# Attention stage: four-slot softmax-sum ring with a looser accumulate wait, and single-buffered denominator and output staging

A Trainium2 kernel in raw Bass, reviewed for correctness before it was run.

## The reference

~~~python
import numpy as np
import jax
import jax.numpy as jnp
def _softmax(x, axis=-1):
    return jax.nn.softmax(x, axis=axis)
def _gelu(x):
    return jax.nn.gelu(x, approximate=True)
def _silu(x):
    return jax.nn.silu(x)
def _sigmoid(x):
    return jax.nn.sigmoid(x)
def _layernorm(x, axis=-1, eps=1e-05):
    m = jnp.mean(x, axis=axis, keepdims=True)
    v = jnp.var(x, axis=axis, keepdims=True)
    return (x - m) / jnp.sqrt(v + eps)
def _scatter_add(tgt, idx, src, axis=0):
    return tgt.at[idx].add(src)
def _segment_sum(src, seg, n):
    return jax.ops.segment_sum(src, seg, n)
kernel_name = 'mk_cond_seq_d2_seqx_r2_78c132'
def setup_inputs(seed: int=0):
    np.random.seed(seed)
    _w = jnp.asarray
    def _rec_inputs():
        import jax
        import jax.numpy as jnp
        _rk = jax.random.key(seed)
        x = 7.22e-05 + 1 * jax.random.normal(jax.random.fold_in(_rk, 1), (4, 1024, 512), jnp.float32)
        _lenS = 1024 - jax.random.randint(jax.random.fold_in(_rk, 7), (4,), 0, max(1, 1024 // 4) + 1, jnp.int32)
        _lenS2 = 1024 - jax.random.randint(jax.random.fold_in(_rk, 8), (4,), 0, max(1, 1024 // 4) + 1, jnp.int32)
        cond_1024 = 0.0061147 + 1.02565 * jax.random.normal(jax.random.fold_in(_rk, 11), (4, 512), jnp.float32)
        return (x, cond_1024)
    x, cond_1024 = _rec_inputs()
    def _L0_cond_setup():
        import jax, jax.numpy as jnp
        import numpy as np
        DIM = 512
        FF_MULT = 2
        EPS = 1e-06
        def _ln(x):
            mu = jnp.mean(x, axis=-1, keepdims=True)
            var = jnp.mean(jnp.square(x - mu), axis=-1, keepdims=True)
            return (x - mu) * jax.lax.rsqrt(var + EPS)
        key = jax.random.key(seed)
        ks = jax.random.split(key, 12)
        b, n, d = (4, 1024, DIM)
        h = FF_MULT * d
        s = lambda fan_in: 1.0 / np.sqrt(fan_in)
        return {'x': jax.random.normal(ks[0], (b, n, d), jnp.float32), 't': jax.random.normal(ks[1], (b, d), jnp.float32), 'ada_w': jax.random.normal(ks[2], (d, 6 * d), jnp.float32) * s(d), 'ada_b': jnp.zeros((6 * d,), jnp.float32), 'ssm_w1': jax.random.normal(ks[3], (d, d), jnp.float32) * s(d), 'ssm_b1': jnp.zeros((d,), jnp.float32), 'ssm_w2': jax.random.normal(ks[4], (d, d), jnp.float32) * s(d), 'ssm_b2': jnp.zeros((d,), jnp.float32), 'ff_w1': jax.random.normal(ks[5], (d, h), jnp.float32) * s(d), 'ff_b1': jnp.zeros((h,), jnp.float32), 'ff_w2': jax.random.normal(ks[6], (h, d), jnp.float32) * s(h), 'ff_b2': jnp.zeros((d,), jnp.float32)}
    _L0_cond_all = _L0_cond_setup()
    _L0_cond_in = {k: v for k, v in _L0_cond_all.items() if k in ('ada_w', 'ada_b', 'ssm_w1', 'ssm_b1', 'ssm_w2', 'ssm_b2', 'ff_w1', 'ff_b1', 'ff_w2', 'ff_b2')}
    del _L0_cond_all
    def _L1_cond_setup():
        import jax, jax.numpy as jnp
        import numpy as np
        EPS = 1e-05
        def _sln(h, w, ln_g, ln_b, Wg, bg, Wb, bb):
            mu = jnp.mean(h, axis=-1, keepdims=True)
            var = jnp.mean((h - mu) ** 2, axis=-1, keepdims=True)
            ln = (h - mu) / jnp.sqrt(var + EPS) * ln_g + ln_b
            gamma = (w @ Wg.T + bg)[:, None, :]
            beta = (w @ Wb.T + bb)[:, None, :]
            return gamma * ln + beta
        key = jax.random.key(seed)
        ks = jax.random.split(key, 20)
        B, N, D = (4, 512, 512)
        F = 4 * D
        s = lambda fan: 1.0 / np.sqrt(fan)
        inp = {'hidden': jax.random.normal(ks[0], (B, N, D), jnp.float32), 'w': jax.random.normal(ks[1], (B, D), jnp.float32), 'ln_g': jnp.ones((D,), jnp.float32), 'ln_b': jnp.zeros((D,), jnp.float32), 'Wg': jax.random.normal(ks[2], (D, D), jnp.float32) * s(D), 'bg': jnp.zeros((D,), jnp.float32), 'Wb': jax.random.normal(ks[3], (D, D), jnp.float32) * s(D), 'bb': jnp.zeros((D,), jnp.float32), 'Wqkv': jax.random.normal(ks[4], (3 * D, D), jnp.float32) * s(D), 'bqkv': jnp.zeros((3 * D,), jnp.float32), 'Wp': jax.random.normal(ks[5], (D, D), jnp.float32) * s(D), 'bp': jnp.zeros((D,), jnp.float32), 'W1': jax.random.normal(ks[6], (F, D), jnp.float32) * s(D), 'b1': jnp.zeros((F,), jnp.float32), 'W2': jax.random.normal(ks[7], (D, F), jnp.float32) * s(F), 'b2': jnp.zeros((D,), jnp.float32), 'num_heads': 16}
        return inp
    _L1_cond_all = _L1_cond_setup()
    _L1_cond_in = {k: v for k, v in _L1_cond_all.items() if k in ('ln_g', 'ln_b', 'Wg', 'bg', 'Wb', 'bb', 'Wqkv', 'bqkv', 'Wp', 'bp', 'W1', 'b1', 'W2', 'b2')}
    del _L1_cond_all
    return {'x': x, 'cond_1024': cond_1024, 'L0_cond_ada_w': _L0_cond_in['ada_w'], 'L0_cond_ada_b': _L0_cond_in['ada_b'], 'L0_cond_ssm_w1': _L0_cond_in['ssm_w1'], 'L0_cond_ssm_b1': _L0_cond_in['ssm_b1'], 'L0_cond_ssm_w2': _L0_cond_in['ssm_w2'], 'L0_cond_ssm_b2': _L0_cond_in['ssm_b2'], 'L0_cond_ff_w1': _L0_cond_in['ff_w1'], 'L0_cond_ff_b1': _L0_cond_in['ff_b1'], 'L0_cond_ff_w2': _L0_cond_in['ff_w2'], 'L0_cond_ff_b2': _L0_cond_in['ff_b2'], 'L1_cond_ln_g': _L1_cond_in['ln_g'], 'L1_cond_ln_b': _L1_cond_in['ln_b'], 'L1_cond_Wg': _L1_cond_in['Wg'], 'L1_cond_bg': _L1_cond_in['bg'], 'L1_cond_Wb': _L1_cond_in['Wb'], 'L1_cond_bb': _L1_cond_in['bb'], 'L1_cond_Wqkv': _L1_cond_in['Wqkv'], 'L1_cond_bqkv': _L1_cond_in['bqkv'], 'L1_cond_Wp': _L1_cond_in['Wp'], 'L1_cond_bp': _L1_cond_in['bp'], 'L1_cond_W1': _L1_cond_in['W1'], 'L1_cond_b1': _L1_cond_in['b1'], 'L1_cond_W2': _L1_cond_in['W2'], 'L1_cond_b2': _L1_cond_in['b2']}
def reference(x, cond_1024, L0_cond_ada_w, L0_cond_ada_b, L0_cond_ssm_w1, L0_cond_ssm_b1, L0_cond_ssm_w2, L0_cond_ssm_b2, L0_cond_ff_w1, L0_cond_ff_b1, L0_cond_ff_w2, L0_cond_ff_b2, L1_cond_ln_g, L1_cond_ln_b, L1_cond_Wg, L1_cond_bg, L1_cond_Wb, L1_cond_bb, L1_cond_Wqkv, L1_cond_bqkv, L1_cond_Wp, L1_cond_bp, L1_cond_W1, L1_cond_b1, L1_cond_W2, L1_cond_b2):
    import jax
    import jax.numpy as jnp
    def _L0_cond_ref(x, t, ada_w, ada_b, ssm_w1, ssm_b1, ssm_w2, ssm_b2, ff_w1, ff_b1, ff_w2, ff_b2):
        import jax, jax.numpy as jnp
        import numpy as np
        DIM = 512
        FF_MULT = 2
        EPS = 1e-06
        def _ln(x):
            mu = jnp.mean(x, axis=-1, keepdims=True)
            var = jnp.mean(jnp.square(x - mu), axis=-1, keepdims=True)
            return (x - mu) * jax.lax.rsqrt(var + EPS)
        emb = jnp.dot(jax.nn.silu(t), ada_w) + ada_b
        shift_msa, scale_msa, gate_msa, shift_mlp, scale_mlp, gate_mlp = jnp.split(emb, 6, axis=-1)
        norm = _ln(x) * (1.0 + scale_msa[:, None]) + shift_msa[:, None]
        h = jax.nn.gelu(jnp.dot(norm, ssm_w1) + ssm_b1, approximate=False)
        ssm_out = jnp.dot(h, ssm_w2) + ssm_b2
        x = x + gate_msa[:, None] * ssm_out
        norm2 = _ln(x) * (1.0 + scale_mlp[:, None]) + shift_mlp[:, None]
        hf = jax.nn.gelu(jnp.dot(norm2, ff_w1) + ff_b1, approximate=True)
        ff_out = jnp.dot(hf, ff_w2) + ff_b2
        x = x + gate_mlp[:, None] * ff_out
        return x
    def _L1_cond_ref(hidden, w, ln_g, ln_b, Wg, bg, Wb, bb, Wqkv, bqkv, Wp, bp, W1, b1, W2, b2, num_heads):
        import jax, jax.numpy as jnp
        import numpy as np
        EPS = 1e-05
        def _sln(h, w, ln_g, ln_b, Wg, bg, Wb, bb):
            mu = jnp.mean(h, axis=-1, keepdims=True)
            var = jnp.mean((h - mu) ** 2, axis=-1, keepdims=True)
            ln = (h - mu) / jnp.sqrt(var + EPS) * ln_g + ln_b
            gamma = (w @ Wg.T + bg)[:, None, :]
            beta = (w @ Wb.T + bb)[:, None, :]
            return gamma * ln + beta
        B, N, D = hidden.shape
        hd = D // num_heads
        h = _sln(hidden, w, ln_g, ln_b, Wg, bg, Wb, bb)
        qkv = (h @ Wqkv.T + bqkv).reshape(B, N, num_heads, hd, 3)
        q = jnp.moveaxis(qkv[..., 0], 2, 1)
        k = jnp.moveaxis(qkv[..., 1], 2, 1)
        v = jnp.moveaxis(qkv[..., 2], 2, 1)
        energy = jnp.einsum('bhqd,bhkd->bhqk', q, k)
        att = jax.nn.softmax(energy, axis=-1) / D ** 0.5
        out = jnp.einsum('bhqk,bhkd->bhqd', att, v)
        out = jnp.moveaxis(out, 1, 2).reshape(B, N, D)
        out = out @ Wp.T + bp
        h1 = out + hidden
        h2 = _sln(h1, w, ln_g, ln_b, Wg, bg, Wb, bb)
        return h2 + h1
    x = _L0_cond_ref(x, cond_1024, L0_cond_ada_w, L0_cond_ada_b, L0_cond_ssm_w1, L0_cond_ssm_b1, L0_cond_ssm_w2, L0_cond_ssm_b2, L0_cond_ff_w1, L0_cond_ff_b1, L0_cond_ff_w2, L0_cond_ff_b2)
    x = _L1_cond_ref(x, cond_1024, L1_cond_ln_g, L1_cond_ln_b, L1_cond_Wg, L1_cond_bg, L1_cond_Wb, L1_cond_bb, L1_cond_Wqkv, L1_cond_bqkv, L1_cond_Wp, L1_cond_bp, L1_cond_W1, L1_cond_b1, L1_cond_W2, L1_cond_b2, 16)
    return x
_drawn_inputs = setup_inputs
def setup_inputs(seed=0):
    import zlib
    import numpy as np
    out = dict(_drawn_inputs(seed))
    spreads = {'L0_cond_ada_b': (0.0, 0.1),
     'L0_cond_ssm_b1': (0.0, 0.1),
     'L0_cond_ssm_b2': (0.0, 0.1),
     'L0_cond_ff_b1': (0.0, 0.1),
     'L0_cond_ff_b2': (0.0, 0.1),
     'L1_cond_ln_g': (1.0, 0.2),
     'L1_cond_ln_b': (0.0, 0.1),
     'L1_cond_bg': (0.0, 0.1),
     'L1_cond_bb': (0.0, 0.1),
     'L1_cond_bqkv': (0.0, 0.8),
     'L1_cond_bp': (0.0, 0.1),
     'L1_cond_b1': (0.0, 0.1),
     'L1_cond_b2': (0.0, 0.1)}
    factors = {}
    for name, (base, spread) in spreads.items():
        noise = np.random.default_rng([zlib.crc32(name.encode()), seed]).standard_normal(out[name].shape)
        drawn = base * np.exp(spread * noise) if base else spread * noise
        out[name] = jnp.asarray(drawn.astype(out[name].dtype))
    for name, factor in factors.items():
        out[name] = (out[name] * factor).astype(out[name].dtype)
    return out
~~~

## The kernel before

This version passed the check below.

Parts that the change does not touch are left out, as marked.

~~~python
from contextlib import ExitStack
from itertools import islice
import concourse.bass as bass
from concourse import mybir
P = 128
B, N, D = 4, 1024, 512
T = B * N
FF = 2 * D
H, HD = 16, 32
KT = D // P
FT = FF // P
CH = 512
NCH = T // CH
TT = CH // P
G = B * KT
HG = P // HD
KC = N // P
QH = N // CH
RING = 3
STACK_LOADS = 9
A_RING = 4
UNITS = HG * TT
LEAD = 6
FIRST_MAXIMA = 8 * LEAD
# ... lines 25 to 27 left out
ALU = mybir.AluOpType
ACT = mybir.ActivationFunctionType
AX = mybir.AxisListType
SHIFT_MSA, SCALE_MSA, GATE_MSA, SHIFT_MLP, SCALE_MLP, GATE_MLP, GAMMA, BETA, SLN_S, SLN_T, BIAS_MSA, BIAS_MLP = range(12)
ROW_ORDER = (SHIFT_MSA, SCALE_MSA, GATE_MSA, SHIFT_MLP, SCALE_MLP)
LATE_ROWS = (GATE_MLP, GAMMA, BETA)
TURNED = (SCALE_MSA, SHIFT_MSA, SCALE_MLP, SHIFT_MLP, SLN_S, SLN_T)
SPREAD = (GATE_MLP, GATE_MSA, SLN_S, SLN_T, BIAS_MLP, BIAS_MSA)
C_B1, C_FB1, C_BQ, C_BK = 0, KT, KT + FT, KT + FT + KT
NCOL = KT + FT + 2 * KT
R_B2, R_FB2, R_BV, R_BP = range(4)
HI, LO = 0, 1
TERMS = ((HI, HI), (HI, LO), (LO, HI))
# ... lines 41 to 52 left out
def early(nc, *specs):
    with ExitStack() as ctx:
        return [ctx.enter_context(nc.sbuf_tensor(*spec)) for spec in specs]
def load_stack_keys(eng, sh, ks, g, slot, rows=range(3)):
    for row in rows:
        src = sh.qk_d[1, (HI, LO, HI)[row], g].rearrange("(j d) n -> d j n", d=HD)
        eng.dma_start(ks[HD * row:HD * (row + 1), slot].bitcast(F32), src).then_inc(sh.stack_loaded[slot], 16)
def load_stack_queries(eng, sh, qs, g, slot, half, rows=range(3)):
    for row in rows:
        src = sh.qk_d[0, (HI, HI, LO)[row], g, :, half * CH:(half + 1) * CH].rearrange("(j d) n -> d j n", d=HD)
        eng.dma_start(qs[HD * row:HD * (row + 1), slot, half].bitcast(F32), src).then_inc(sh.stack_loaded[slot], 16)
def load_stack(eng, sh, qs, ks, g, slot):
    load_stack_keys(eng, sh, ks, g, slot)
    for half in range(QH):
        load_stack_queries(eng, sh, qs, g, slot, half)
def load_attended(eng, sh, s, parts=range(KT)):
    for k in parts:
        eng.dma_start(sh.projection_a[s % A_RING][:, k].bitcast(F32),
                      sh.at_d[KT * (s // QH) + k, s % QH]).then_inc(sh.a_loaded[s % A_RING], 16)
def load_residual(eng, sh, s):
    eng.dma_start(sh.projection_x[s % A_RING], sh.x2_d[s * CH:(s + 1) * CH].rearrange("(t p) d -> p t d", p=P)).then_inc(sh.x_loaded[s % A_RING], 16)
# ... lines 74 to 95 left out
def setup_stage(nc, sh, x_in, cond_t, ada_w, row_bias, colpack, neg_mask, ident_in, weights):
    with ExitStack() as ctx:
        def sb(name, shape, dt=F32):
            return ctx.enter_context(nc.sbuf_tensor(name, shape, dt))
        def sem(name):
            return ctx.enter_context(nc.semaphore(name))
        NROWS = len(ROW_ORDER)
# ... lines 103 to 130 left out
        ROW_BANKS = 3
# ... lines 132 to 147 left out
        def _(act):
# ... lines 149 to 157 left out
            act.wait_ge(raw_loaded[0], 16)
            nc.scalar.copy(sh.w0[:, HI, 0, :], sh.w0_raw[:, LO, 0, :]).then_inc(w_hi, 1)
            act.wait_ge(mod_ready, 1)
            act.wait_ge(sh.turned1, TT)
# ... lines 162 to 167 left out
            act.wait_ge(raw_loaded[1], 16)
            nc.scalar.copy(sh.w0[:, HI, 1, :], sh.w0_raw[:, LO, 1, :]).then_inc(w_hi, 1)
        @block.tensor
        def _(pe):
# ... lines 172 to 200 left out
        def _(dve):
# ... lines 202 to 233 left out
            for t in range(TT):
                nc.vector.tensor_scalar(sh.xn1[:, t, :], sh.xa[:, t, :], mv[:, t, 0:1], rstd[:, t:t + 1],
                                        ALU.subtract, ALU.mult).then_inc(xn_ready, 1)
            finish_row(GATE_MSA)
            dve.wait_ge(rows_ready, GATE_MSA + 1)
            nc.vector.tensor_tensor(rows[:, NROWS, :], rows[:, NROWS, :], rows[:, GATE_MSA, :], ALU.mult).then_inc(bias_gated, 1)
            low_weight(0)
            hi_part(0)
# ... lines 242 to 249 left out
        def _(pool):
# ... lines 251 to 262 left out
            for k in range(KT):
                pool.wait_ge(sh.gt_hi, k + 1)
                nc.gpsimd.tensor_tensor(nt[:, LO, k, :], gt[:, k % 2, :], nt[:, HI, k, :].bitcast(F32), ALU.subtract).then_inc(sh.gt_lo, 1)
            pool.wait_ge(rows_stored, 32)
            pool.wait_ge(mod_ready, 2)
            pool.wait_ge(w_lo, 2)
def l0_stage(nc, sh, x_in, ada_w, wg_t, wb_t, row_bias, lngb, weights, wqkv):
    with ExitStack() as ctx:
        def sb(name, shape, dt=F32):
            return ctx.enter_context(nc.sbuf_tensor(name, shape, dt))
        def sem(name):
            return ctx.enter_context(nc.semaphore(name))
# ... lines 275 to 279 left out
        with nc.sbuf_tensor("l0_hf_raw", [P, 4, KT, D], F32) as raw:
# ... lines 281 to 283 left out
        LATE_BIAS = 3
# ... lines 285 to 325 left out
        PER = 4 + KT + KT + FT
# ... lines 327 to 490 left out
        def _(act):
            def slot_free(u):
                return [] if isinstance(u, int) and u < 2 else [(gt_hi, u - 1), (gt_lo, u - 1)]
            def affine(which, s, prev, b, half):
                for k in range(KT):
                    wait_apart(act, sh.act_passed, [(turned[which], TT * (s + 1))] + slot_free(uses(*prev) + k))
                    nc.scalar.activation(gt[:, k % 2, :], half[k][:], ACT.Identity,
                                         bias=sh.mod[:, 2 * which + 1, k, bass.ds(b, 1)],
                                         scale=sh.mod[:, 2 * which, k, bass.ds(b, 1)]).then_inc(gt_full, 1)
            def gelu(func, done, s, at, ms, col, halves):
                for n, m in enumerate(ms):
                    act.wait_ge(done, len(ms) * s + n + 1)
# ... lines 503 to 506 left out
            def step(s, parity, b, b_next, last):
                lo, hi = banks(parity, 0), banks(parity, 1)
                gelu(ACT.Gelu, l1_done, s, U_L1, range(KT), C_B1, lo)
                if isinstance(s, int) and s == 0:
                    for n in range(2, 6):
                        act.wait_ge(ff_loaded[n - 2], 16)
                        nc.scalar.copy(sh.w0[:, HI, n, :], sh.w0_raw[:, LO, n, :]).then_inc(ff_hi, 1)
                affine(1, s, (s, U_T2), b, hi)
                if not last:
# ... lines 516 to 523 left out
            for c in range(3):
                act.wait_ge(qkv_loaded[c], 16)
                nc.scalar.copy(sh.w0[:, HI, c, :], sh.w0_raw[:, LO, c, :]).then_inc(qkv_hi, 1)
        @block.vector
        def _(dve):
# ... lines 529 to 539 left out
            def ln_apply(which, s, src, dst=None):
                dst = xn[which] if dst is None else dst
                dve.wait_ge(rstd_ready[which], s + which)
                for t in range(TT):
                    if which == 1 and not (isinstance(s, int) and s == 0):
                        dve.wait_ge(turned[which], TT * (s - 1) + t + 1)
                    nc.vector.tensor_scalar(dst[:, t, :], src[:, t, :], mv[:, which, t, 0:1], rstd[:, which, t:t + 1],
                                            ALU.subtract, ALU.mult).then_inc(xn_ready[which], 1)
            def residual(which, s, half, src, dst, done, ready):
                for t in range(TT):
                    dve.wait_ge(done, TT * s + t + 1)
                    dve.wait_ge(biased[which], TT * s + t + 1)
                    nc.vector.tensor_tensor(half[t][:], half[t][:], gate[:, which, :], ALU.mult).then_inc(gated[which], 1)
                    dve.wait_ge(gated[which], TT * s + t + 1)
                    nc.vector.tensor_tensor(dst[:, t, :], half[t][:], src[:, t, :], ALU.add).then_inc(ready, 1)
# ... lines 555 to 601 left out
        def _(pool):
            def lo_parts(u0, n, dst):
                for i in range(n):
                    pool.wait_ge(gt_hi, u0 + i + 1)
                    nc.gpsimd.tensor_tensor(dst[:, LO, i, :], gt[:, i % 2, :], dst[:, HI, i, :].bitcast(F32),
                                            ALU.subtract).then_inc(gt_lo, 1)
            def inv_std(which, s, eps=0):
                s = s - (1 - which)
# ... lines 610 to 624 left out
            def finish_late_rows():
                gate_mlp, gamma, beta, bias = (rows[:, n] for n in range(4))
                pool.wait_ge(late_ready, len(LATE_ROWS))
                pool.dma_start(sh.rows_d[SPREAD.index(GATE_MLP)], gate_mlp).then_inc(late_stored, 16)
                nc.gpsimd.tensor_tensor(bias, bias, gate_mlp, ALU.mult).then_inc(late_step, 1)
                nc.gpsimd.tensor_tensor(sln[:, 2], gamma, sln[:, 0], ALU.mult).then_inc(late_step, 1)
                nc.gpsimd.tensor_tensor(sln[:, 3], gamma, sln[:, 1], ALU.mult).then_inc(late_step, 1)
                pool.wait_ge(late_step, 1)
                pool.dma_start(sh.rows_d[SPREAD.index(BIAS_MLP)], bias).then_inc(late_stored, 16)
# ... lines 634 to 669 left out
def qkv_stage(nc, sh):
    with ExitStack() as ctx:
        def sb(name, shape, dt=F32):
            return ctx.enter_context(nc.sbuf_tensor(name, shape, dt))
        def sem(name):
            return ctx.enter_context(nc.semaphore(name))
        NM = 2 * KT
# ... lines 677 to 844 left out
        def _(dve):
            def norm(s, slot, loads):
# ... lines 847 to 853 left out
                for t in range(TT):
                    dve.wait_ge(turned, TT * (s - 1) + t + 1)
                    nc.vector.tensor_scalar(xn[:, t, :], x[slot][:, t, :], mv[:, t, 0:1], rstd[:, t:t + 1],
                                            ALU.subtract, ALU.mult).then_inc(xn_ready, 1)
            def hi_parts(s, parity):
                for k in range(KT):
# ... lines 860 to 865 left out
            def negate_first():
# ... lines 867 to 869 left out
                dve.wait_ge(sh.maxima_joined, 1)
                nc.vector.tensor_scalar(sh.neg_t[:, HI].bitcast(F32R), joined, -1.0, None, ALU.mult).then_inc(sh.negt_hi, 1)
                dve.wait_ge(sh.negt_hi, 1)
                nc.vector.scalar_tensor_tensor(sh.neg_t[:, LO], joined, -1.0, sh.neg_t[:, HI], ALU.mult, ALU.subtract).then_inc(sh.negt_taken, 1)
            def step(s, parity, loads):
                maxima = iter(range(FIRST_MAXIMA))
                if loads is not None:
                    norm(s + 1, 1 - parity, loads)
                for m in range(NM):
# ... lines 879 to 882 left out
                    nc.vector.scalar_tensor_tensor(qk[:, m, LO, :], ps[m][:], sh.cols[:, C_BQ + m:C_BQ + m + 1],
                                                   qk[:, m, HI, :].bitcast(F32), ALU.add, ALU.subtract).then_inc(qk_lo, 1)
                if loads is not None:
                    hi_parts(s + 1, 1 - parity)
# ... lines 887 to 914 left out
        def _(pool):
# ... lines 916 to 920 left out
            def lo_parts(s, parity):
                for k in range(KT):
                    pool.wait_ge(gt_hi, KT * s + k + 1)
                    nc.gpsimd.tensor_tensor(nt[:, parity, LO, k, :], gt[:, k, :],
                                            nt[:, parity, HI, k, :].bitcast(F32), ALU.subtract).then_inc(gt_lo, 1)
            lo_parts(0, 0)
            inv_std(1)
# ... lines 928 to 933 left out
def attention_stage(nc, sh, wp_t):
    with ExitStack() as ctx:
        def sb(name, shape, dt=F32):
            return ctx.enter_context(nc.sbuf_tensor(name, shape, dt))
        def sem(name):
            return ctx.enter_context(nc.semaphore(name))
        STEPS = QH * KC
        PAIRS = STEPS // 2
        SWITCH = PAIRS - LEAD
        TURN = (SWITCH + PAIRS // 2, SWITCH)
        QUADS = PAIRS // 2
        LAG = 3
        SPAN = PAIRS // QH
        FRONT = ("M", "E") * 5 + ("E", "M") * 3
        PARTS = 2
        DC = CH // PARTS
        ROWS = P // HG
        DW = CH // ROWS
        x01, a23, a01, x23, sh.style = early(nc, *PROJECTION_TILES)
        sh.projection_a = [a01[:, 0], a01[:, 1], a23[:, 0], a23[:, 1]]
        sh.projection_x = [x01[:, 0], x01[:, 1], x23[:, 0], x23[:, 1]]
        sb("at_stacks_place", [P, 2 * RING * HG * N])
        qs, ks = sh.early_qs, sh.early_ks
        v = sb("at_v", [P, RING, KC, P])
        probs = sb("at_probs", [P, 4, HG, CH])
        sums = sb("at_sums", [P, 3, HG, CH])
        av_sb = sb("at_av_sb", [P, QH, CH])
        den_sb = sb("at_den_sb", [P, QH, CH])
        rden = sb("at_rden", [P, QH, CH])
        den_c = sb("at_den_c", [P, QH, DW])
        rden_c = sb("at_rden_c", [P, QH, DW])
        out = sb("at_out", [P, QH, 2, CH], F32R)
        mrow, neg_t = sh.mrow, sh.neg_t
        ones_col = sb("at_ones_col", [P, HD])
        wp_raw = sh.wp_raw
        stack_loaded = sh.stack_loaded
        negm_loaded, e_done, max_done = sh.negm_loaded, sh.e_done, sh.max_done
        mrow_turned, maxima_joined = sh.mrow_turned, sh.maxima_joined
        negt_hi, negt_taken = sh.negt_hi, sh.negt_taken
        ones_ready, ones_col_ready = sem("at_ones_ready"), sem("at_ones_col_ready")
        et_done, exp_done = sem("at_et_done"), sem("at_exp_done")
        av_done, av_taken = sem("at_av_done"), sem("at_av_taken")
        pair_ready, quad_ready = sem("at_pair_ready"), sem("at_quad_ready")
        den_done, den_taken = sem("at_den_done"), sem("at_den_taken")
        den_spread = [sem(f"at_den_spread{i}") for i in range(QH)]
        rden_ready = sem("at_rden_ready")
        rden_stored = [sem(f"at_rden_stored{i}") for i in range(QH)]
        rden_loaded = [sem(f"at_rden_loaded{i}") for i in range(QH)]
        last_hi = sem("at_last_hi")
        prod_ready, out_hi, out_ready = sem("at_prod_ready"), sem("at_out_hi"), sem("at_out_ready")
        wp_loaded, wp_split, wp_lo = sem("at_wp_loaded"), sem("at_wp_split"), sem("at_wp_lo")
        out_free = sh.out_free
        et, em = sh.ps[0:3], sh.ps[3:6]
        av_ps, den_ps = sh.ps[6], sh.ps[7]
        SOFTMAX_SCALE = float(D) ** -0.5
        LOADS = 16 * (STACK_LOADS + 1)
        def halves(g, h):
            return QH * g + h + 1
        def groups(eng, group):
# ... lines 993 to 1009 left out
        def _(sp):
            def load_part(g, slot, part):
                if QUADS * (g - 2) + part > 0:
                    sp.wait_ge(quad_ready, 16 * (QUADS * (g - 2) + part))
                if part == 0:
                    if g > 2:
# ... lines 1016 to 1025 left out
            def load_projection(g, part):
                sp.wait_ge(quad_ready, 16 * (QUADS * g + part))
                if part == 0:
                    sp.wait_ge(av_done, STEPS * g)
                    for half in range(QH):
                        sp.wait_ge(out_free[half], 16 * (KT + 1))
                    load_attended(sp, sh, 0, range(2))
                if part == 1:
# ... lines 1034 to 1041 left out
                    load_style(sp, sh, 1)
            def load_v(g, slot):
                sp.dma_start(v[:, slot], sh.v_d[g]).then_inc(stack_loaded[slot], 16)
            def place_neg(g, slot, half):
                sp.wait_ge(negt_taken, halves(g, half))
                for part in range(2):
                    dst = qs[96 + part:97 + part, slot, half].bitcast(F32).rearrange("o j (c q) -> o (j c) q", q=P)
                    sp.dma_start(dst, neg_t[:, part]).then_inc(negm_loaded, 16)
            def spread_den(g, half):
                sp.wait_ge(den_taken, halves(g, half))
                if not (isinstance(g, int) and g == 0):
                    sp.sem_inc(sh.sp_passed, 1)
                    sp.wait_ge(rden_ready, halves(g, half) - 2)
                sp.sem_inc(sh.sp_passed, 1)
                sp.dma_start(den_c[:, half],
                             den_sb[0:P:HD, half].rearrange("j (r c) -> j r c", c=DW)).then_inc(den_spread[half], 16)
            def widen_rden(g, half):
                first = isinstance(g, int) and g == 0
                sp.wait_ge(rden_ready, halves(g, half))
                if not first:
                    sp.sem_inc(sh.sp_passed, 1)
                    sp.wait_ge(rden_loaded[half], 16 * HG * g)
                sp.sem_inc(sh.sp_passed, 1)
                sp.dma_start(sh.rden_d[half].rearrange("j (r c) -> (j r) c", c=DW), rden_c[:, half]).then_inc(rden_stored[half], 16)
                sp.wait_ge(rden_stored[half], 16 * (g + 1))
                if not first:
                    sp.sem_inc(sh.sp_passed, 1)
                    sp.wait_ge(out_hi, halves(g, half) - 2)
                sp.sem_inc(sh.sp_passed, 1)
                for j in range(HG):
                    sp.dma_start(rden[HD * j:HD * (j + 1), half],
                                 sh.rden_d[half, j].partition_broadcast(HD)).then_inc(rden_loaded[half], 16)
            def store(g, half):
                sp.wait_ge(out_ready, halves(g, half))
                sp.dma_start(sh.at_d[g, half], out[:, half].bitcast(F32)).then_inc(out_free[half], 16)
            def group(g, slot, nth=None, first=False, load=True, with_next=True):
                def fetch(part):
                    if not with_next:
                        load_projection(g, part)
                    elif load:
                        load_part(g + 2, (slot + 2) % RING, part)
                fetch(0)
                if not first:
                    spread_den(g - 1, 1)
                    store(g - 1, 0)
                place_neg(g, slot, 1)
                if not first:
                    widen_rden(g - 1, 1)
                fetch(1)
                fetch(2)
# ... lines 1092 to 1108 left out
        def _(pe):
# ... lines 1110 to 1115 left out
            def turn_max(g, half):
                pe.wait_ge(max_done, 2 * UNITS * halves(g, half))
                if halves(g, half) > 2:
                    pe.wait_ge(den_taken, halves(g, half) - 2)
                for keys in range(2):
                    last = pe.transpose(den_ps[0:UNITS, keys * P:(keys + 1) * P], mrow[:, half, keys], sh.ident[:])
# ... lines 1122 to 1128 left out
            def av(g, slot, i):
                kc = i % KC
                pe.wait_ge(exp_done, HG * (STEPS * g + i + 1))
                if kc == 0 and not (isinstance(g, int) and g == 0 and i == 0):
                    pe.wait_ge(av_taken, QH * g + i // KC)
# ... lines 1134 to 1137 left out
                last.then_inc(av_done, 1)
            def den(g, quad):
                q = QUADS * g + quad
                pe.wait_ge(quad_ready, 16 * (q + 1))
                n = quad % (QUADS // QH)
                if n == 0:
                    if q > 0:
                        pe.wait_ge(den_taken, q // (QUADS // QH))
                    pe.wait_ge(negt_taken, min(halves(g, quad * QH // QUADS) + 1, QH * G))
                for part in range(PARTS):
                    cols = slice(DC * part, DC * (part + 1))
# ... lines 1149 to 1157 left out
            def group(g, slot, nth=None, first=False, load=True, with_next=True):
                nxt = (slot + 1) % RING
                for p in range(PAIRS):
                    if p % SPAN == 0:
                        pe.wait_ge(negm_loaded, 32 * halves(g, p // SPAN))
                    if with_next and p == SWITCH:
                        pe.wait_ge(stack_loaded[nxt], LOADS * (nth + 1))
# ... lines 1165 to 1168 left out
                    for kind in FRONT:
                        if kind == "E":
                            energies(g, slot, 2 * p + e // HG, e % HG)
                            e += 1
                        else:
                            for product in islice(products, 1):
                                max_unit(*product)
# ... lines 1176 to 1187 left out
            pe.wait_ge(pair_ready, PAIRS * G - 1)
            tiles = [sums[:, (QUADS * G - 1) % 2], probs[:, 2], probs[:, 3]]
            for tile in tiles:
                for j in range(HG):
                    last = pe.matmul(den_ps[HD * j:HD * (j + 1), :], ones_col[:], tile[:, j, :], start=False, stop=tile is tiles[-1])
            last.then_inc(den_done, 1)
            pe.wait_ge(wp_lo, KT)
            pe.wait_ge(exp_done, HG * STEPS * G)
            pe.wait_ge(max_done, 2 * QH * UNITS * G)
            project_chunk(pe, sh, 0)
        @block.scalar
        def _(act):
            def take_av(g, half):
                act.wait_ge(av_done, STEPS * g + KC * (half + 1))
                if not (isinstance(g, int) and g == 0):
                    act.wait_ge(out_ready, halves(g, half) - 2)
                nc.scalar.activation(av_sb[:, half], av_ps[:], ACT.Copy, scale=SOFTMAX_SCALE).then_inc(av_taken, 1)
            def split_wp(k):
                act.wait_ge(wp_loaded, 16)
                nc.scalar.copy(sh.wp[:, HI, k], wp_raw[:, k]).then_inc(wp_split, 1)
            def take_den(g, half):
                act.wait_ge(den_done, QUADS // QH * halves(g, half))
                if not (isinstance(g, int) and g == 0):
                    act.wait_ge(den_spread[half], 16 * g)
                nc.scalar.copy(den_sb[:, half], den_ps[:]).then_inc(den_taken, 1)
            def group(g, slot, nth=None, first=False, load=True, with_next=True):
                for i in range(STEPS):
                    if not (first and i < 4):
                        act.wait_ge(av_done, STEPS * g + i - 3)
                        act.wait_ge(pair_ready, PAIRS * g + (i - 4) // 2 + 1)
                    for j in range(HG):
                        n = HG * (STEPS * g + i) + j
                        act.wait_ge(et_done, n + 1)
                        nc.scalar.activation(probs[:, i % 4, j, :], et[n % 3][:], ACT.Exp).then_inc(exp_done, 1)
                    if g == 1 and i % KC in (3, 5):
                        split_wp(2 * (i // KC) + (i % KC - 3) // 2)
                    if i % KC == KC - 1:
                        take_av(g, i // KC)
                    if i == 3 and not first:
                        take_den(g - 1, 1)
# ... lines 1228 to 1233 left out
        def _(dve):
# ... lines 1235 to 1238 left out
            def negate_max(g, half):
                joined = den_ps[0:UNITS, 2 * P:3 * P]
                dve.wait_ge(mrow_turned, halves(g, half))
                nc.vector.tensor_reduce(joined, den_ps[0:UNITS, 0:2 * P].rearrange("u (k c) -> u c k", c=P), AX.X, ALU.max).then_inc(maxima_joined, 1)
                dve.wait_ge(maxima_joined, halves(g, half))
                if not (g == 0 and half == 0):
                    dve.wait_ge(negm_loaded, 32 * (halves(g, half) - 1))
                nc.vector.tensor_scalar(neg_t[:, HI].bitcast(F32R), joined, -1.0, None, ALU.mult).then_inc(negt_hi, 1)
                dve.wait_ge(negt_hi, halves(g, half))
                nc.vector.scalar_tensor_tensor(neg_t[:, LO], joined, -1.0, neg_t[:, HI], ALU.mult, ALU.subtract).then_inc(negt_taken, 1)
            def remain_wp(k):
                dve.wait_ge(wp_split, k + 1)
                nc.vector.tensor_tensor(sh.wp[:, LO, k], wp_raw[:, k], sh.wp[:, HI, k].bitcast(F32), ALU.subtract).then_inc(wp_lo, 1)
            def invert(g, half):
                dve.wait_ge(den_spread[half], 16 * (g + 1))
                if not (isinstance(g, int) and g == 0):
                    dve.wait_ge(rden_stored[half], 16 * g)
                nc.vector.reciprocal(rden_c[:, half], den_c[:, half]).then_inc(rden_ready, 1)
            def group(g, slot, nth=None, first=False, load=True, with_next=True):
                for p in range(PAIRS):
# ... lines 1259 to 1261 left out
                        remain_wp(p - (PAIRS - KT))
                    if p == TURN[1]:
                        negate_max(g, 1)
                    if with_next and p == TURN[0]:
                        negate_max(g + 1, 0)
                    if p == 2 and not first:
                        invert(g - 1, 1)
                    if p == SPAN + 2:
                        invert(g, 0)
            nc.vector.memset(ones_col[:], 1.0).then_inc(ones_col_ready, 1)
            dve.sem_inc(out_free[0], 16)
            dve.sem_inc(out_free[1], 16)
            groups(dve, group)
            dve.wait_ge(den_taken, halves(G - 1, 1))
            dve.wait_ge(out_hi, halves(G - 1, 1) - 2)
            nc.vector.reciprocal(rden[:, 1], den_sb[:, 1]).then_inc(rden_ready, 1)
            dve.wait_ge(rden_ready, halves(G - 1, 1))
            dve.wait_ge(av_taken, halves(G - 1, 1))
            dve.wait_ge(out_ready, halves(G - 1, 1) - 2)
            dve.wait_ge(out_free[1], 16 * G)
            nc.vector.tensor_tensor(out[:, 1, HI], av_sb[:, 1], rden[:, 1], ALU.mult).then_inc(last_hi, 1)
            nc.vector.tensor_tensor(av_sb[:, 1], av_sb[:, 1], rden[:, 1], ALU.mult).then_inc(last_hi, 1)
            dve.wait_ge(last_hi, 2)
            dve.wait_ge(out_ready, halves(G - 1, 0))
            nc.vector.tensor_tensor(out[:, 1, LO], av_sb[:, 1], out[:, 1, HI].bitcast(F32), ALU.subtract).then_inc(out_ready, 1)
        @block.gpsimd
        def _(pool):
            def multiply(g, half):
                pool.wait_ge(av_taken, halves(g, half))
                pool.wait_ge(rden_loaded[half], 16 * HG * (g + 1))
                nc.gpsimd.tensor_tensor(av_sb[:, half], av_sb[:, half], rden[:, half], ALU.mult).then_inc(prod_ready, 1)
            def round_off(g, half):
                pool.wait_ge(prod_ready, halves(g, half))
                pool.wait_ge(out_free[half], 16 * (g + 1))
                nc.gpsimd.tensor_copy(out[:, half, HI], av_sb[:, half]).then_inc(out_hi, 1)
            def remain(g, half):
                pool.wait_ge(prod_ready, halves(g, half))
                pool.wait_ge(out_hi, halves(g, half))
                nc.gpsimd.tensor_tensor(out[:, half, LO], av_sb[:, half], out[:, half, HI].bitcast(F32), ALU.subtract).then_inc(out_ready, 1)
            def group(g, slot, nth=None, first=False, load=True, with_next=True):
                for pair in range(PAIRS if with_next else PAIRS - 1):
                    if not first:
                        for half in range(QH):
                            if pair == SPAN * half:
                                multiply(g - 1, half)
                            if pair == SPAN * half + 1:
                                round_off(g - 1, half)
                            if pair == SPAN * half + 2:
                                remain(g - 1, half)
                    quad, second = divmod(PAIRS * g + pair, 2)
                    pool.wait_ge(exp_done, HG * (STEPS * g + 2 * pair + 2))
                    if second and quad >= 1:
                        pool.wait_ge(quad_ready, 16 * quad)
                    if not second and quad >= 2:
                        pool.wait_ge(den_done, quad - 1)
                    into, a = sums[:, 2 if second else quad % 2], 2 * pair % 4
                    nc.gpsimd.tensor_tensor(into, probs[:, a], probs[:, a + 1], ALU.add).then_inc(pair_ready, 1)
                    if second:
                        pool.wait_ge(pair_ready, PAIRS * g + pair + 1)
                        pool.dma_start(sums[:, quad % 2].rearrange("p j c -> p (j c)"), into.rearrange("p j c -> p (j c)"),
                                       accum_op=ALU.add).then_inc(quad_ready, 16)
            nc.gpsimd.memset(ks[96:98, 0:RING - 1].bitcast(F32), 1.0).then_inc(ones_ready, 1)
            pool.wait_ge(ones_ready, 1)
            groups(pool, group)
            multiply(G - 1, 0)
            round_off(G - 1, 0)
            remain(G - 1, 0)
Z_RING = 4
PROJECTION_TILES = (("o_x01", [P, 2, TT, D], F32), ("o_a23", [P, 2, KT, 2, CH], F32R), ("o_a01", [P, 2, KT, 2, CH], F32R),
                    ("o_x23", [P, 2, TT, D], F32), ("o_style", [P, 2, 2, D], F32))
PROJECTION_WORDS = 2 * 2 * TT * D + 2 * 2 * KT * 2 * CH + 2 * 2 * D
def out_stage(nc, sh, y_out):
    with ExitStack() as ctx:
        def sb(name, shape, dt=F32):
            return ctx.enter_context(nc.sbuf_tensor(name, shape, dt))
        def sem(name):
            return ctx.enter_context(nc.semaphore(name))
# ... lines 1339 to 1353 left out
        LAST = NCH - 1
        block = ctx.enter_context(nc.Block())
        @block.sync
        def _(sp):
            def load_chunk(s):
                if s >= A_RING:
                    sp.wait_ge(p_done, TT * (s - A_RING + 1))
                if s == LAST - 1:
                    for half in range(QH):
                        sp.wait_ge(sh.out_free[half], 16 * (G + 1))
                load_attended(sp, sh, s)
                if s >= A_RING:
# ... lines 1366 to 1372 left out
        def _(act):
# ... lines 1374 to 1381 left out
            for i in range(Z_RING):
                act.wait_ge(z_free[i], 16 * (NCH // Z_RING + (TT - 1 if i == LAST % Z_RING else 0)))
        @block.tensor
        def _(pe):
# ... lines 1386 to 1388 left out
        def _(dve):
# ... lines 1390 to 1397 left out
            def centre(s, t):
                dve.wait_ge(mv_ready, TT * s + t + 1)
                nc.vector.scalar_tensor_tensor(z[:, s % Z_RING, t, :], h1[:, s % 2, t, :], mv[:, s % 2, t, 0:1],
                                               sh.style[:, s // 2 % 2, 0], ALU.subtract, ALU.mult).then_inc(centred, 1)
            def finish(s, t):
                dve.wait_ge(centred, TT * s + t + 1)
                dve.wait_ge(h1t_ready, TT * s + t + 1)
                nc.vector.scalar_tensor_tensor(z[:, s % Z_RING, t, :], z[:, s % Z_RING, t, :], rstd[:, s % 2, t:t + 1], h1t[:, t, :],
                                               ALU.mult, ALU.add).then_inc(y_ready, 1)
            def output_ready(s):
                dve.wait_ge(st_loaded[s // 2 % 2], 32 * (s // 4 + 1))
# ... lines 1409 to 1453 left out
def build(nc, x, cond_t, ada_w, wg_t, wb_t, row_bias, lngb, colpack, biasrows, neg_mask, ident, w1, w2, fw1, fw2, wqkv, wp_t, y,
          stages=5):
    with ExitStack() as ctx:
        sh = Shared()
        def sb(name, shape, dt=F32):
            return ctx.enter_context(nc.sbuf_tensor(name, shape, dt))
        sh.psum = ctx.enter_context(nc.psum_tensor("banks", [P, 8, CH], F32))
# ... lines 1461 to 1468 left out
        sh.e_done, sh.max_done, sh.mrow_turned, sh.maxima_joined, sh.negt_hi, sh.negt_taken, sh.negm_loaded = (
            ctx.enter_context(nc.semaphore("at_" + name))
            for name in ("e_done", "max_done", "mrow_turned", "maxima_joined", "negt_hi", "negt_taken", "negm_loaded"))
        sh.rows_stored = ctx.enter_context(nc.semaphore("su_rows_stored"))
        sh.late_stored = ctx.enter_context(nc.semaphore("l0_late_stored"))
        sh.cond, sh.silu = sh.mod[:, 4], sh.mod[:, 5]
        sh.gt_full, sh.gt_hi, sh.gt_lo, sh.turned1 = (ctx.enter_context(nc.semaphore("l0_" + name))
                                                      for name in ("gt_full", "gt_hi", "gt_lo", "t1_done"))
        sh.act_passed, sh.dve_passed, sh.pe_passed, sh.sp_passed = (ctx.enter_context(nc.semaphore(f"{e}_passed")) for e in ("act", "dve", "pe", "sp"))
        sh.biasrows_in = biasrows
        sh.rows_d = nc.dram_tensor("rows_scratch", [len(SPREAD), B, D], F32, kind="Internal").ap()
        sh.x2_d = nc.dram_tensor("x2_scratch", [T, D], F32, kind="Internal").ap()
        sh.qk_d = nc.dram_tensor("qk_scratch", [2, 2, G, P, N], F32, kind="Internal").ap()
        sh.v_d = nc.dram_tensor("v_scratch", [G, P, KC, P], F32, kind="Internal").ap()
        sh.rden_d = nc.dram_tensor("rden_scratch", [QH, HG, CH], F32, kind="Internal").ap()
        sh.at_d = nc.dram_tensor("attn_scratch", [G, QH, P, 2, CH], F32, kind="Internal").ap()
# ... lines 1485 to 1487 left out
        sh.stack_loaded = [ctx.enter_context(nc.semaphore(f"stack_loaded{i}")) for i in range(RING)]
        sh.a_loaded, sh.x_loaded, sh.st_loaded = ([ctx.enter_context(nc.semaphore(f"o_{n}_loaded{i}")) for i in range(size)]
                                                  for n, size in (("a", A_RING), ("x", A_RING), ("st", 2)))
        sh.out_free = [ctx.enter_context(nc.semaphore(f"at_out_free{i}")) for i in range(QH)]
        sh.p_done, sh.h1_ready = (ctx.enter_context(nc.semaphore("o_" + n)) for n in ("p_done", "h1_ready"))
        sh.early_qs, sh.early_ks = early(nc, ("early_qs", [P, RING, QH, HG, CH], F32R), ("early_ks", [P, RING, HG, N], F32R))
        with ExitStack() as l0:
            with nc.sbuf_tensor("l0_weights_raw", [P, 2, 6, 2048], F32) as raw:
                sh.w0_raw = raw
            sh.w0 = l0.enter_context(nc.sbuf_tensor("l0_weights", [P, 2, 6, 2048], F32R))
            sh.xa = l0.enter_context(nc.sbuf_tensor("chunk_in", [P, TT, D], F32))
            sh.xn2 = l0.enter_context(nc.sbuf_tensor("tokens_normed", [P, TT, D], F32))
            with ExitStack() as first:
                with nc.sbuf_tensor("l0_nt_raw", [P, 2, TT, D], F32) as raw:
                    sh.xn1 = raw[:, LO]
                sh.nt = first.enter_context(nc.sbuf_tensor("l0_nt", [P, 2, KT, CH], F32R))
                sh.gt = first.enter_context(nc.sbuf_tensor("l0_gt", [P, 2, CH], F32))
# ... lines 1505 to 1507 left out
            sh.mrow = ctx.enter_context(nc.sbuf_tensor("at_mrow", [P, QH, 2, UNITS], F32, side="right"))
            sh.neg_t = ctx.enter_context(nc.sbuf_tensor("at_neg_t", [UNITS, 2, P], F32, side="right"))
            if stages >= 3:
                qkv_stage(nc, sh)
        with nc.sbuf_tensor("wp_raw", [P, 2, KT, D], F32, side="right") as raw:
            sh.wp_raw = raw[:, LO]
        sh.wp = ctx.enter_context(nc.sbuf_tensor("wp", [P, 2, KT, D], F32R, side="right"))
# ... lines 1515 to 1545 left out
def kernel(**inputs):
# ... lines 1547 to 1550 left out
    args = {k: nc.dram_tensor(k, v.shape, mybir.dt.from_np(v.dtype), kind="ExternalInput").ap() for k, v in arrays.items()}
    y = nc.dram_tensor("y", (T, D), F32, kind="ExternalOutput").ap()
# ... lines 1553 to 1556 left out
~~~

## The change

The softmax denominators are built by adding pairs of probability tiles on GpSimd and folding each second pair sum into the first with an accumulating DMA. The change gives the second pair sum two slots in place of one, so that the sum of one quad can be formed while the previous quad's accumulate is still moving. To pay for the extra 8 KiB per partition, `den_sb` and `out` shrink from one buffer per query half to one shared buffer. Their waits move to the other half's completion semaphore.

~~~diff
--- before.py
+++ after.py
@@ -955,15 +955,15 @@
         sb("at_stacks_place", [P, 2 * RING * HG * N])
         qs, ks = sh.early_qs, sh.early_ks
         v = sb("at_v", [P, RING, KC, P])
         probs = sb("at_probs", [P, 4, HG, CH])
-        sums = sb("at_sums", [P, 3, HG, CH])
+        sums = sb("at_sums", [P, 4, HG, CH])
         av_sb = sb("at_av_sb", [P, QH, CH])
-        den_sb = sb("at_den_sb", [P, QH, CH])
+        den_sb = sb("at_den_sb", [P, CH])
         rden = sb("at_rden", [P, QH, CH])
         den_c = sb("at_den_c", [P, QH, DW])
         rden_c = sb("at_rden_c", [P, QH, DW])
-        out = sb("at_out", [P, QH, 2, CH], F32R)
+        out = sb("at_out", [P, 2, CH], F32R)
         mrow, neg_t = sh.mrow, sh.neg_t
         ones_col = sb("at_ones_col", [P, HD])
         wp_raw = sh.wp_raw
         stack_loaded = sh.stack_loaded
@@ -1053,9 +1053,9 @@
                     sp.sem_inc(sh.sp_passed, 1)
                     sp.wait_ge(rden_ready, halves(g, half) - 2)
                 sp.sem_inc(sh.sp_passed, 1)
                 sp.dma_start(den_c[:, half],
-                             den_sb[0:P:HD, half].rearrange("j (r c) -> j r c", c=DW)).then_inc(den_spread[half], 16)
+                             den_sb[0:P:HD].rearrange("j (r c) -> j r c", c=DW)).then_inc(den_spread[half], 16)
             def widen_rden(g, half):
                 first = isinstance(g, int) and g == 0
                 sp.wait_ge(rden_ready, halves(g, half))
                 if not first:
@@ -1072,9 +1072,9 @@
                     sp.dma_start(rden[HD * j:HD * (j + 1), half],
                                  sh.rden_d[half, j].partition_broadcast(HD)).then_inc(rden_loaded[half], 16)
             def store(g, half):
                 sp.wait_ge(out_ready, halves(g, half))
-                sp.dma_start(sh.at_d[g, half], out[:, half].bitcast(F32)).then_inc(out_free[half], 16)
+                sp.dma_start(sh.at_d[g, half], out[:].bitcast(F32)).then_inc(out_free[half], 16)
             def group(g, slot, nth=None, first=False, load=True, with_next=True):
                 def fetch(part):
                     if not with_next:
                         load_projection(g, part)
@@ -1206,11 +1206,11 @@
                 act.wait_ge(wp_loaded, 16)
                 nc.scalar.copy(sh.wp[:, HI, k], wp_raw[:, k]).then_inc(wp_split, 1)
             def take_den(g, half):
                 act.wait_ge(den_done, QUADS // QH * halves(g, half))
-                if not (isinstance(g, int) and g == 0):
-                    act.wait_ge(den_spread[half], 16 * g)
-                nc.scalar.copy(den_sb[:, half], den_ps[:]).then_inc(den_taken, 1)
+                if halves(g, half) > 1:
+                    act.wait_ge(den_spread[1 - half], 16 * (g + half))
+                nc.scalar.copy(den_sb[:], den_ps[:]).then_inc(den_taken, 1)
             def group(g, slot, nth=None, first=False, load=True, with_next=True):
                 for i in range(STEPS):
                     if not (first and i < 4):
                         act.wait_ge(av_done, STEPS * g + i - 3)
@@ -1273,32 +1273,32 @@
             dve.sem_inc(out_free[1], 16)
             groups(dve, group)
             dve.wait_ge(den_taken, halves(G - 1, 1))
             dve.wait_ge(out_hi, halves(G - 1, 1) - 2)
-            nc.vector.reciprocal(rden[:, 1], den_sb[:, 1]).then_inc(rden_ready, 1)
+            nc.vector.reciprocal(rden[:, 1], den_sb[:]).then_inc(rden_ready, 1)
             dve.wait_ge(rden_ready, halves(G - 1, 1))
             dve.wait_ge(av_taken, halves(G - 1, 1))
             dve.wait_ge(out_ready, halves(G - 1, 1) - 2)
-            dve.wait_ge(out_free[1], 16 * G)
-            nc.vector.tensor_tensor(out[:, 1, HI], av_sb[:, 1], rden[:, 1], ALU.mult).then_inc(last_hi, 1)
+            dve.wait_ge(out_free[0], 16 * (G + 1))
+            nc.vector.tensor_tensor(out[:, HI], av_sb[:, 1], rden[:, 1], ALU.mult).then_inc(last_hi, 1)
             nc.vector.tensor_tensor(av_sb[:, 1], av_sb[:, 1], rden[:, 1], ALU.mult).then_inc(last_hi, 1)
             dve.wait_ge(last_hi, 2)
             dve.wait_ge(out_ready, halves(G - 1, 0))
-            nc.vector.tensor_tensor(out[:, 1, LO], av_sb[:, 1], out[:, 1, HI].bitcast(F32), ALU.subtract).then_inc(out_ready, 1)
+            nc.vector.tensor_tensor(out[:, LO], av_sb[:, 1], out[:, HI].bitcast(F32), ALU.subtract).then_inc(out_ready, 1)
         @block.gpsimd
         def _(pool):
             def multiply(g, half):
                 pool.wait_ge(av_taken, halves(g, half))
                 pool.wait_ge(rden_loaded[half], 16 * HG * (g + 1))
                 nc.gpsimd.tensor_tensor(av_sb[:, half], av_sb[:, half], rden[:, half], ALU.mult).then_inc(prod_ready, 1)
             def round_off(g, half):
                 pool.wait_ge(prod_ready, halves(g, half))
-                pool.wait_ge(out_free[half], 16 * (g + 1))
-                nc.gpsimd.tensor_copy(out[:, half, HI], av_sb[:, half]).then_inc(out_hi, 1)
+                pool.wait_ge(out_free[1 - half], 16 * (g + half + 1))
+                nc.gpsimd.tensor_copy(out[:, HI], av_sb[:, half]).then_inc(out_hi, 1)
             def remain(g, half):
                 pool.wait_ge(prod_ready, halves(g, half))
                 pool.wait_ge(out_hi, halves(g, half))
-                nc.gpsimd.tensor_tensor(out[:, half, LO], av_sb[:, half], out[:, half, HI].bitcast(F32), ALU.subtract).then_inc(out_ready, 1)
+                nc.gpsimd.tensor_tensor(out[:, LO], av_sb[:, half], out[:, HI].bitcast(F32), ALU.subtract).then_inc(out_ready, 1)
             def group(g, slot, nth=None, first=False, load=True, with_next=True):
                 for pair in range(PAIRS if with_next else PAIRS - 1):
                     if not first:
                         for half in range(QH):
@@ -1309,13 +1309,13 @@
                             if pair == SPAN * half + 2:
                                 remain(g - 1, half)
                     quad, second = divmod(PAIRS * g + pair, 2)
                     pool.wait_ge(exp_done, HG * (STEPS * g + 2 * pair + 2))
-                    if second and quad >= 1:
-                        pool.wait_ge(quad_ready, 16 * quad)
+                    if second and quad >= 2:
+                        pool.wait_ge(quad_ready, 16 * (quad - 1))
                     if not second and quad >= 2:
                         pool.wait_ge(den_done, quad - 1)
-                    into, a = sums[:, 2 if second else quad % 2], 2 * pair % 4
+                    into, a = sums[:, 2 * second + quad % 2], 2 * pair % 4
                     nc.gpsimd.tensor_tensor(into, probs[:, a], probs[:, a + 1], ALU.add).then_inc(pair_ready, 1)
                     if second:
                         pool.wait_ge(pair_ready, PAIRS * g + pair + 1)
                         pool.dma_start(sums[:, quad % 2].rearrange("p j c -> p (j c)"), into.rearrange("p j c -> p (j c)"),
~~~

## The check

The check is the build for the chip, then a run in the instruction-level simulator with its race detector on. The run must end, and the outputs must be finite and agree with the reference within bounds. The ways it can end:

A. it passes
B. a data race: two accesses to the same memory (SBUF, PSUM or DRAM) that nothing orders, a PSUM bank conflict among them
C. a semaphore race: a wait that different increments can meet, or an increment or clear that is not ordered with a wait and can change what the wait sees
D. deadlock or hang: instructions wait on each other for ever, whether the build finds the cycle, the simulator stops, or the run times out
E. NaN or inf turns up in an output or on the way
F. wrong values: finite, but they differ from the reference by more than the check allows
G. a read of memory that was never written or still holds another tile's data, or an access out of bounds
H. the build refuses the kernel: no space, an operand or instruction that the hardware rules do not allow, or a check of the builder such as low-precision accumulation
I. the chip stops the program with an error

## The review, before the run

**Space.** `sums` grows from 24 to 32 KiB per partition, `den_sb` shrinks from 4 to 2 KiB and `out` from 8 to 4 KiB, a net gain of 2 KiB. The stacks, `v`, `probs`, `sums` and the small tiles come to about 186 KiB, and the right side (`wp`, `mrow`, `neg_t`) to about 17 KiB. That is near 204 KiB of roughly 208, plus the small persistent tiles. It is tight but should fit. The projection overlay covers the stacks and part of `v`, which lie before `sums`, so it does not move.

**`out`, one buffer.**
- `round_off(g, 0)` waits for `out_free[1]` at 16(g+1). That is the seed of 16 plus g stores, so store(g-1, 1) has landed.
- `round_off(g, 1)` waits for `out_free[0]` at 16(g+2), so store(g, 0) has landed.
- `remain` follows `out_hi`, and the store follows `out_ready`.
- The tail waits for `out_free[0]` at 16(G+1), which includes store(G-1, 0).
- In group g, SP issues store(g-1, 0) after Pool's pair 2. Pool needs it at pair 5, so no cycle appears.

**`den_sb`, one buffer.**
- `take_den(g, 0)` waits for `den_spread[1]` at 16g, and `take_den(g, 1)` waits for `den_spread[0]` at 16(g+1). Each is exactly the preceding spread.
- Spreads of one half are kept apart by `rden_ready`.
- SP issues spread(g-1, 1) early in group g, before ACT needs it.
- The final reciprocal follows the last `den_taken`.
- `g` behaves as a Python int here, since `divmod` and `if g > 2` already rely on that, so `halves(g, half) > 1` is sound.

**`sums`, data.** Quad q uses slots q%2 and 2+q%2. The first is rewritten after `den_done` reaches q-1, so den(q-2) is over. The second is rewritten after `quad_ready` reaches 16(q-1), meant to say that the accumulate of q-2 is over. As addresses this is a correct two-deep ring, provided the semaphore values mean what they say.

**`quad_ready`, the least trusted place.** The old `pool.wait_ge(quad_ready, 16 * quad)` let DMA q start only after DMA q-1 had completed. With one DMA in flight, each multiple of 16 named one transfer.

The new wait is 16(quad-1), so DMAs q-1 and q can both be outstanding, and both do `.then_inc(quad_ready, 16)`. PE's den(q-1) waits for `quad_ready` at 16q, which increments of either DMA can meet. The Trainium skill's DMA page warns of exactly this: sixteen engines finish independently, and a later transfer's increments can fill an earlier one's count. Being on one queue does not order completions.

With numbers, take q = 2. Pool needs 16 before its second sum, then issues DMA 2 while DMA 1 may be running. den(1) waits for 32 and can be satisfied by 16 from DMA 0 plus a mix from DMAs 1 and 2. SP's `load_part` and `load_projection` waits, and Pool's own reuse wait, have the same weakness.

Another chain might still order the two DMAs. Before DMA q, Pool has `exp_done` through pair 2q+1 and `den_done` at q-1, which covers only den(q-2). The exps of pair 2q+1 need PE's energies of that pair, `av_done` at 4q and `pair_ready` at 2q.

`LAG = 3`, the `den_ps` turns at pairs 2 and 6, and `take_den` at i == 3 all place den(q-1) in pair 2q+1. If it follows that pair's `FRONT` energies, nothing orders DMA q-1 before DMA q. Only a den placed ahead of `FRONT` would rescue it, and that line is hidden. Such a placement would also have made the old wait redundant and the new slot pointless. Elsewhere the kernel gives the transfers of each half a semaphore of their own (`den_spread`, `out_free`, `rden_loaded`).

**Numerics.** The arithmetic is unchanged. Every slot is written before it is read.

Chances: A 19%, B 5%, C 66%, D 2%, E 0.5%, F 1%, G 0.5%, H 5.5%, I 0.5%.

Forecast: C

## The result

The version failed with a semaphore race.

~~~text
SemaphoreRace: Pool (I-17864) increments semaphore 228:at_quad_ready from 16 to 32 and is not ordered after SP (I-5699)'s wait for it >= 16, which can be met by Pool (I-17858) (incremented it to 16) and also by this update: on hardware the wait may pass after either.
~~~

## Why

The fault is the relaxed wait on `quad_ready` in Pool's `group`. The constants give `STEPS = QH * KC = 16`, `PAIRS = 8` and `QUADS = 4`. Each quad but the kernel's last, whose final pair PE adds directly, ends with one accumulating DMA that does `.then_inc(quad_ready, 16)`, and all quads share that one semaphore.

Before the change, Pool ran `if second and quad >= 1: pool.wait_ge(quad_ready, 16 * quad)` ahead of the second pair sum, and so ahead of the DMA. Accumulate q could not start until q accumulates had completed. At most one was in flight, so each multiple of 16 named one transfer.

After the change the guard is `quad >= 2` and the threshold is `16 * (quad - 1)`. For quad 1 there is no wait on `quad_ready` at all. Pool issues accumulate 0, forms the two sums of quad 1 and issues accumulate 1. `pool.wait_ge(pair_ready, ...)` before `dma_start` orders only Pool's additions.

The message fits these first two transfers. The only printed increments of `quad_ready` come from the accumulates, 16 each, so an update to 16 and an update from 16 to 32 are the first two. The printed SP wait with threshold 16 is in `load_part`. In group 0 it is called with `g + 2`, so `16 * (QUADS * (g - 2) + part)` is 0 for part 0, which is skipped, and 16 for part 1. That wait is meant to see quad 0 finished. With accumulate 1 unordered against accumulate 0, either update can release it.

The SP line is unchanged, and it passed before. In that version accumulate 1 was also not visibly ordered after SP's wait, but it was ordered after accumulate 0's completion through Pool's own wait. That this ordering satisfied the checker is an inference from the two results.

PE's `pe.wait_ge(quad_ready, 16 * (q + 1))` in `den` and Pool's new reuse wait rest on the same ambiguous count. The message names neither.

No repair is shown. A small one that keeps the four slots is to put the old condition just before the accumulate: after `pool.wait_ge(pair_ready, PAIRS * g + pair + 1)`, when `quad >= 1`, add `pool.wait_ge(quad_ready, 16 * quad)`. The second sum still forms in its own slot while the previous accumulate moves, but only one accumulate is in flight. The relaxed wait then becomes redundant, because the previous quad has already waited for `16 * (quad - 1)`. By the code this should remove the reported race, since it restores the meaning of the count. Not run.

To keep two accumulates in flight, `quad_ready` could become one semaphore per quad parity, with the waits in Pool, PE and SP rewritten to match. Not run.

The slot arithmetic `2 * second + quad % 2` does not cause the race. The single-buffered `den_sb` and `out`, with their waits, do not touch `quad_ready`. The evidence does not show that those parts would pass, because only one failure is reported.

## On a chip

It could do harm. The Trainium skill's page "DMA: Bandwidth & Descriptors" states that two DMAs in flight on one semaphore can fill each other's counts, and it reports stale data read on trn2 from that. By the code, PE's `den` could then use a sum slot whose accumulate has not landed and give wrong denominators; the reported SP wait paces loads, and whether its early release alone would spoil data is not shown.

## The review in hindsight

The forecast was right. The deciding step was comparing the old and new thresholds: the old wait kept one DMA in flight, while under the new one "DMAs q-1 and q can both be outstanding", both incrementing `quad_ready` by 16. It also listed SP's `load_part` among the waits that lose their meaning, and that is the printed wait the message fits.

The worked example was later than needed. It took q = 2 and PE's den(1), and it left open a rescue by a den placed ahead of `FRONT`. Quad 1 is plainer: the guard `quad >= 2` leaves it with no wait on `quad_ready`, and SP's threshold of 16 in group 0 can be read from `load_part`. The tool's message, read with the earlier version's pass, indicates that whatever PE does in the omitted lines does not order those first two accumulates.

## What to carry to other kernels

When a wait is loosened because a buffer gained a slot, check the semaphore as well as the buffer: the wait may also have been what kept one DMA in flight on it. If two DMAs that increment the same semaphore can overlap, a threshold that counts one of them and not the other no longer says which one has landed, and every waiter with such a threshold is affected, including those on engines the change does not touch. Give each in-flight slot its own semaphore, or wait for the earlier transfer just before issuing the next. Work through the first trips of the loop, where a raised guard such as `quad >= 2` can remove the wait altogether.
